# MetaFormer block: attention mixing, then a top-2 mixture-of-experts feed-forward

A Trainium2 kernel in raw Bass, and a series of changes to it. Each change is traced through the code, then its result is given.

The kernel normalises 2048 tokens, mixes them by softmax attention, routes each token to two of eight experts and adds the gated expert outputs back. GpSimd scatters token rows into `xs` by expert. The vector engine turns the expert counts into a `table` of 39 subtiles in phases, so that early pairs of subtiles run while later blocks are still being routed. The sync engine reads `table` and loads rows and weights, and the tensor, scalar and vector engines run each of the 20 pairs through three `up`, `silu`, `multiply` and `down` steps. GpSimd then scatters the gated results to `ys`. All order across engines comes from counted semaphores, and rings such as `x_in`, `weights`, `hid` and `y_out` are reused behind waits on their consumers.

## The inputs

The reference program's inputs, by name, type and shape:

~~~text
x: float32 [8, 64, 16, 16]
L0_conv_w_kq: float32 [32, 64]
L0_conv_b_kq: float32 [32]
L0_conv_w_v: float32 [32, 64]
L0_conv_b_v: float32 [32]
L0_conv_w_o: float32 [64, 32]
L0_conv_b_o: float32 [64]
L0_ffn_router_w: float32 [8, 64]
L0_ffn_w1: float32 [8, 682, 64]
L0_ffn_w2: float32 [8, 64, 682]
L0_ffn_w3: float32 [8, 682, 64]
~~~

## The kernel

This version passes the check below. Parts that the changes do not touch are left out, as marked.

~~~python
from contextlib import ExitStack
import concourse.bass as bass
from concourse import mybir
F32 = mybir.dt.float32
F32R = mybir.dt.float32r
BF16 = mybir.dt.bfloat16
I32 = mybir.dt.int32
U32 = mybir.dt.uint32
ALU = mybir.AluOpType
ACT = mybir.ActivationFunctionType
AX = mybir.AxisListType
B, C, N = 8, 64, 256
CK = 32
E, H = 8, 682
K_TOP = 2
P = 128
TILES = B * N // P
BLK = 512
NBLK = B * N // BLK
TPB = BLK // P
BPB = BLK // N
EPS = (1e-6, 1e-5)
SUB = P
HALVES = 2
PAIR = HALVES * SUB
CAP = B * N
NS = E + (K_TOP * CAP - 1) // SUB
NT = -(-NS // HALVES)
MOST = CAP // SUB
KNOWN = (2, 3, NBLK)
PHASES = len(KNOWN)
OPENED = (0, 8, 16, NS)
assert all(OPENED[p + 1] <= -(-(K_TOP * BLK * KNOWN[p] - E * (SUB - 1)) // SUB) for p in range(PHASES - 1))
RW = C + 2
ID, GATE = C, C + 1
CHUNKS = -(-H // P)
HP = CHUNKS * P
WW = HP + CHUNKS * C
STEPS = CHUNKS // 2
PARK = K_TOP * CAP
YROWS = PARK + NS * SUB
WSLOTS = 8
XRING = 8
RING = 4
HRING = 2 * STEPS
def metaformer(nc, x_tok, projections, value_output, b_o, experts, xs, ys, out):
    with ExitStack() as ctx:
        def sb(name, shape, dt=F32):
            return ctx.enter_context(nc.sbuf_tensor(name, shape, dt))
        def sem(name):
            return ctx.enter_context(nc.semaphore(name))
        bank = [ctx.enter_context(nc.psum_tensor(f"bank{i}", [P, BLK], F32)) for i in range(8)]
        ident = sb("ident", [P, P])
        neg_half = sb("neg_half", [P, TILES])
        ones_row = sb("ones_row", [1, P])
        before = sb("before", [P, P], BF16)
        ones = sb("ones", [P, P], BF16)
        order = sb("order", [P, E])
        base = sb("base", [P, E])
        steps_sub = sb("steps_sub", [P, MOST])
        upto = sb("upto", [P, E, E])
        slot_at = sb("slot_at", [P, NS])
        slot_no = sb("slot_no", [P, 1])
        y_row = sb("y_row", [P, NS], I32)
        weights = sb("weights", [P, WSLOTS, WW])
        proj = sb("proj", [P, CK + E + 1])
        wk = sb("wk", [P, P // CK, CK], F32R)
# ... lines 68 to 73 left out
        xn = sb("xn", [P, TILES, 2, C])
        rows = sb("rows", [P, TILES, K_TOP, RW])
        parts = sb("parts", [P, 2, TILES, 6])
        moments = sb("moments", [P, 2, TILES, 2])
# ... lines 78 to 91 left out
        index8 = sb("index8", [P, TPB, E], U32)
        chosen = sb("chosen", [P, TILES, K_TOP, E])
        taken = sb("taken", [P, NBLK, TPB, E], BF16)
        in_block = sb("in_block", [P, E])
        carry = sb("carry", [P, NBLK + 1, E], BF16)
        place = sb("place", [P, TPB, K_TOP, E])
        pos = sb("pos", [P, NBLK, TPB * K_TOP], I32)
        shift = sb("shift", [P, TILES, E])
        expo = sb("expo", [P, TILES, E])
# ... lines 101 to 110 left out
        left = sb("left", [P, E])
        passed = sb("passed", [P, NS, E - 1])
        starts = sb("starts", [P, NS, E - 1])
        owner = sb("owner", [P, NS])
        first = sb("first", [P, NS])
        of_owner = sb("of_owner", [P, NS, E])
        starts_e = sb("starts_e", [P, NS, E])
        owned = sb("owned", [P, NS])
        row_at = sb("row_at", [P, NS])
        limit = sb("limit", [P, NS])
        table = sb("table", [P, 2, NS], I32)
        keep = sb("keep", [P, NS], I32)
        zeros = sb("zeros", [P, E * CAP * RW // (NBLK * P)])
        x_in = sb("x_in", [P, XRING, HALVES, RW])
        x_pairs = sb("x_pairs", [P, 2, HALVES, 2, C])
        x_cols = sb("x_cols", [P, 2, PAIR])
        act_sb = sb("act_sb", [P, 3, BLK])
        hid = sb("hid", [P, HRING, BLK])
        y_cols = sb("y_cols", [P, 2, P])
        y_out = sb("y_out", [P, RING, HALVES, C])
        y_in = sb("y_in", [P, TILES, K_TOP, C])
        total_y = sb("total_y", [P, TILES, C])
        result = sb("result", [P, B, P])
# ... lines 134 to 167 left out
        zeros_made, xs_cleared = sem("zeros_made"), sem("xs_cleared")
        dispatched = [sem(f"dispatched{p}") for p in range(PHASES)]
        counted, counts_ready = sem("counted"), sem("counts_ready")
        keep_ready, table_ready = sem("keep_ready"), sem("table_ready")
        w_loaded = [sem(f"w_loaded{i}") for i in range(WSLOTS)]
        x_in_loaded = [sem(f"x_in_loaded{i}") for i in range(XRING)]
        x_paired, y_row_ready = sem("x_paired"), sem("y_row_ready")
        x_turned, x_cols_ready = sem("x_turned"), sem("x_cols_ready")
        h1_done, h3_done = sem("h1_done"), sem("h3_done")
        silu_done, hid_done, hid_used = sem("silu_done"), sem("hid_done"), sem("hid_used")
        y_copied, y_turned, gated = sem("y_copied"), sem("y_turned"), sem("gated")
        y_scattered = [sem(f"y_scattered{i}") for i in range(RING)]
        y_loaded = [sem(f"y_loaded{q}") for q in range(NBLK)]
        pair_added, summed = sem("pair_added"), sem("summed")
        result_turned, result_ready = sem("result_turned"), sem("result_ready")
        stored = sem("stored")
        S_BANK, PT_BANK, O_BANK, U_BANK = bank[0:2], bank[2:4], bank[4], bank[5]
        T_BANK, K_BANK = bank[6], bank[7]
        H1_BANK, H3_BANK, Y_BANK, X_BANK, R_BANK = bank[0:2], bank[2:5], bank[5], bank[6], bank[7]
        CONST_DMAS = 3
        TABLES = 9 + PHASES
        PER_TILE = 16 * HALVES
        def halves(i):
            return range(min(HALVES, NS - HALVES * i))
        def live(i, columns):
            n = len(halves(i))
            return columns.rearrange("p (c q) -> p c q", q=PAIR)[:, :, 0:n * SUB]
        def tiles(k):
            return slice(TPB * k, TPB * (k + 1))
        def phase_of(k):
            return next(p for p in range(PHASES) if k < KNOWN[p])
        def pairs_of(p):
            return range(-(-OPENED[p] // HALVES), -(-OPENED[p + 1] // HALVES))
        block = ctx.enter_context(nc.Block())
        @block.sync
        def _(sp):
            own = (tiles(0), slice(TPB, TILES))
            sp.dma_start(x_sb[:, own[0], :], x_tok[:, own[0], :]).then_inc(x_loaded[0], 16)
            sp.dma_start(proj[:], projections).then_inc(consts_loaded, 16)
            sp.dma_start(vo[:], value_output).then_inc(consts_loaded, 16)
            sp.dma_start(bo[:], b_o).then_inc(consts_loaded, 16)
            sp.dma_start(x_sb[:, own[1], :], x_tok[:, own[1], :]).then_inc(x_loaded[1], 16)
            sp.wait_ge(zeros_made, 1)
            for q in range(NBLK):
                sp.dma_start(xs[E * CAP // NBLK * q:E * CAP // NBLK * (q + 1), :].rearrange("(p r) c -> p (r c)", p=P),
                             zeros[:]).then_inc(xs_cleared, 16)
            def load_weights(i, owners):
                if i >= WSLOTS // HALVES:
                    sp.wait_ge(hid_used, STEPS * (i - WSLOTS // HALVES + 1))
                for h in halves(i):
                    s = (HALVES * i + h) % WSLOTS
                    sp.dma_start(weights[:, s, :], experts[bass.ds(owners[h], 1)].rearrange("o p c -> p (o c)")
                                 ).then_inc(w_loaded[s], 16)
            for p in range(PHASES):
                blocks = KNOWN[p] - (KNOWN[p - 1] if p else 0)
                sp.wait_ge(table_ready, p + 1)
                for i in pairs_of(p):
                    owners = [sp.value_load(table[0:1, 0, HALVES * i + h:HALVES * i + h + 1],
                                            min_val=0, max_val=E - 1) for h in halves(i)]
                    at = [sp.value_load(table[0:1, 1, HALVES * i + h:HALVES * i + h + 1],
                                        min_val=0, max_val=E * CAP - SUB) for h in halves(i)]
                    if p == 0:
                        load_weights(i, owners)
                    if i == pairs_of(p)[0]:
                        sp.wait_ge(dispatched[p], 16 * TPB * K_TOP * blocks)
                    if i >= XRING:
                        sp.wait_ge(gated, i - XRING + 1)
                    for h in halves(i):
                        sp.dma_start(x_in[:, i % XRING, h, :], xs[bass.ds(at[h], SUB), :]).then_inc(x_in_loaded[i % XRING], 16)
                    if p > 0:
                        load_weights(i, owners)
            for r in range(RING):
                sp.wait_ge(y_scattered[r], 16 * sum(len(halves(i)) for i in range(r, NT, RING)))
            by_token = ys[0:PARK, :].rearrange("(p t k) c -> p t k c", t=TILES, k=K_TOP)
            for q in range(NBLK):
                sp.dma_start(y_in[:, tiles(q), :, :], by_token[:, tiles(q), :, :]).then_inc(y_loaded[q], 16)
            for q in range(NBLK):
                sp.wait_ge(result_ready, q + 1)
                for h in range(2):
                    sp.dma_start(out[:, BPB * q:BPB * (q + 1), P * h:P * (h + 1)],
                                 result[C * h:C * (h + 1), BPB * q:BPB * (q + 1), :]).then_inc(stored, 16)
            sp.wait_ge(stored, 16 * 2 * NBLK)
        @block.gpsimd
        def _(pool):
            nc.gpsimd.memset(ident[:], 0.0).then_inc(ident_zeroed, 1)
            nc.gpsimd.memset(neg_half[:], -0.5).then_inc(consts_made, 1)
            nc.gpsimd.memset(zeros[:], 0.0).then_inc(zeros_made, 1)
            pool.wait_ge(ident_zeroed, 1)
            nc.gpsimd.affine_select(out=ident[:], in_=ident[:], compare_op=ALU.not_equal, fill=1.0, base=0,
                                    pattern=[[-1, P]], channel_multiplier=1).then_inc(consts_made, 1)
            def inverse_deviation(norm, k):
                pool.wait_ge(moments_ready, NBLK * norm + k + 1)
                nc.gpsimd.tensor_scalar(variance[:, norm, tiles(k)], moments[:, norm, tiles(k), 1], EPS[norm], None,
                                        ALU.add).then_inc(variance_ready, 1)
                pool.wait_ge(variance_ready, NBLK * norm + k + 1)
                nc.gpsimd.tensor_tensor(rstd[:, norm, tiles(k)], variance[:, norm, tiles(k)], neg_half[:, tiles(k)],
                                        ALU.pow).then_inc(rstd_ready, 1)
            def count_up(dst, pattern, start, per_partition):
                nc.gpsimd.iota(dst, pattern=pattern, base=start, channel_multiplier=per_partition,
                               allow_small_or_imprecise_dtypes=True).then_inc(tables_made, 1)
            def scatter_rows(k):
                pool.wait_ge(pos_ready, k + 1)
                pool.wait_ge(gates_ready, k + 1)
                pool.wait_ge(tn_ready, k + 1)
                if k == 0:
                    pool.wait_ge(xs_cleared, 16 * NBLK)
                for t in range(TPB):
                    for c in range(K_TOP):
                        at = K_TOP * t + c
                        nc.gpsimd.indirect_dma_start(
                            xs, bass.IndirectOffsetOnAxis(ap=pos[:, k, at:at + 1], axis=0),
                            rows[:, TPB * k + t, c, :], None).then_inc(dispatched[phase_of(k)], 16)
            inverse_deviation(0, 0)
            inverse_deviation(0, 1)
            pool.wait_ge(bias_copied, 1)
            nc.gpsimd.tensor_tensor(x_bias[:], x_sb[:], bias[:].unsqueeze(1).to_broadcast([P, TILES, C]),
                                    ALU.add).then_inc(bias_added, 1)
            for k in range(2, NBLK):
                inverse_deviation(0, k)
            nc.gpsimd.memset(ones[:], 1.0).then_inc(ones_made, 1)
            nc.gpsimd.memset(upto[:], 1.0).then_inc(ones_made, 1)
            count_up(order[:], [[1, E]], 0, 0)
            count_up(carry[:, 0, :], [[CAP // P, E]], 0, 0)
            count_up(rows[:].bitcast(I32)[:, :, :, ID], [[K_TOP, TILES], [1, K_TOP]], 0, TILES * K_TOP)
            pool.wait_ge(ones_made, 2)
            nc.gpsimd.affine_select(out=before[:], in_=ones[:], compare_op=ALU.is_gt, fill=0.0, base=0,
                                    pattern=[[1, P]], channel_multiplier=-1).then_inc(tables_made, 1)
            count_up(base[:], [[CAP, E]], 0, 0)
            count_up(steps_sub[:], [[SUB, MOST]], SUB, 0)
            for p in range(PHASES):
                count_up(slot_at[:, OPENED[p]:OPENED[p + 1]], [[SUB, OPENED[p + 1] - OPENED[p]]], 0, 0)
            count_up(slot_no[:], [[1, 1]], 0, 1)
            count_up(y_row[:], [[SUB, NS]], PARK, 1)
            nc.gpsimd.affine_select(out=upto[:], in_=upto[:], compare_op=ALU.is_ge, fill=0.0, base=0,
                                    pattern=[[1, E], [-1, E]], channel_multiplier=0).then_inc(tables_made, 1)
            inverse_deviation(1, 0)
            inverse_deviation(1, 1)
            inverse_deviation(1, 2)
            scatter_rows(0)
            inverse_deviation(1, 3)
            for k in range(1, NBLK):
                scatter_rows(k)
            for i in range(NT):
                pool.wait_ge(gated, i + 1)
                pool.wait_ge(y_row_ready, i + 1)
                for h in halves(i):
                    nc.gpsimd.indirect_dma_start(
                        ys, bass.IndirectOffsetOnAxis(ap=y_row[:, HALVES * i + h:HALVES * i + h + 1], axis=0),
                        y_out[:, i % RING, h, :], None).then_inc(y_scattered[i % RING], 16)
        @block.scalar
        def _(act):
            def x_high(k):
                act.wait_ge(xT_done, k + 1)
                nc.scalar.copy(x_hi[:, k, :], T_BANK[:]).then_inc(x_hi_ready, 1)
            def kq_high(k):
                act.wait_ge(kq_done, k + 1)
                if k >= 2:
                    act.wait_ge(sim_done, BPB * (k - 1))
                nc.scalar.activation(kq_left[:, k % 2, :], K_BANK[:], ACT.Identity, bias=bk).then_inc(kq_hi_ready, 1)
            def kq_stack(k):
                act.wait_ge(kq_hi_ready, k + 1)
                for part in (slice(0, CK), slice(2 * CK, 3 * CK)):
                    nc.scalar.copy(kq_right[part, k % 2, :], kq_left[0:CK, k % 2, :]).then_inc(kq_stacked[0], 1)
            def u_copy(k):
                act.wait_ge(u_done, k + 1)
                nc.scalar.copy(u_sb[:, tiles(k), 0:C],
                               U_BANK[:, 0:TPB * C].rearrange("p (t c) -> p t c", c=C)).then_inc(u_copied, 1)
            def exponentials(b):
                act.wait_ge(max_ready, b + 1)
                if b >= 2:
                    act.wait_ge(probsT_done, b - 1)
                for i in range(2):
                    nc.scalar.activation(probs[:, b % 2, i, :], S_BANK[b % 2][:, N * i:N * (i + 1)], ACT.Exp,
                                         bias=neg_max[:, b, i:i + 1]).then_inc(probs_ready, 1)
            def probsT_copy(b):
                act.wait_ge(probsT_done, b + 1)
                if b >= 2:
                    act.wait_ge(attn_done, b - 1)
                nc.scalar.copy(probsT[:, b % 2, :, :], PT_BANK[b % 2][:]).then_inc(probsT_copied[1], 1)
            def t_copy(k):
                act.wait_ge(tnT_done, k + 1)
                if k >= 2:
                    act.wait_ge(logits_done, k - 1)
                nc.scalar.copy(t_cols[:, k % 2, :], T_BANK[0:C, :]).then_inc(t_cols_ready, 1)
            def gate_exponents(k):
                act.wait_ge(shifted, k + 1)
                nc.scalar.activation(expo[:, tiles(k), :], shift[:, tiles(k), :], ACT.Exp).then_inc(exponents, 1)
            x_high(0)
            act.wait_ge(consts_loaded, 16 * CONST_DMAS)
            kq_high(0)
            u_copy(0)
# ... lines 359 to 369 left out
                if k + 1 < NBLK:
                    exponentials(BPB * (k + 1))
                    exponentials(BPB * (k + 1) + 1)
                if k + 2 < NBLK:
                    x_high(k + 2)
                    kq_high(k + 2)
                    u_copy(k + 2)
                    kq_stack(k + 2)
                if k >= 2:
                    gate_exponents(k - 2)
                if k >= 1:
                    t_copy(k - 1)
            t_copy(NBLK - 1)
            gate_exponents(NBLK - 2)
            gate_exponents(NBLK - 1)
            nc.scalar.preload_act_table(ACT.Silu)
            def columns(i):
                act.wait_ge(x_turned, i + 1)
                if i >= 2:
                    act.wait_ge(h3_done, STEPS * (i - 1))
                n = SUB * len(halves(i))
                nc.scalar.copy(x_cols[:, i % 2, 0:n], X_BANK[:, 0:n]).then_inc(x_cols_ready, 1)
            def silu(g):
                act.wait_ge(h1_done, g + 1)
                if g >= 3:
                    act.wait_ge(hid_done, g - 2)
                i = g // STEPS
                nc.scalar.activation(live(i, act_sb[:, g % 3, :]), live(i, H1_BANK[g % 2][:]), ACT.Silu
                                     ).then_inc(silu_done, 1)
            def y_copy(i):
                act.wait_ge(hid_used, STEPS * (i + 1))
                if i >= 2:
                    act.wait_ge(y_turned, i - 1)
                n = C * len(halves(i))
                nc.scalar.copy(y_cols[0:n, i % 2, :], Y_BANK[0:n, 0:P]).then_inc(y_copied, 1)
            columns(0)
            for i in range(NT):
                if i >= 2:
                    y_copy(i - 2)
                silu(STEPS * i)
                silu(STEPS * i + 1)
                if i + 1 < NT:
                    columns(i + 1)
                silu(STEPS * i + 2)
            y_copy(NT - 2)
            y_copy(NT - 1)
            for q in range(NBLK):
                act.wait_ge(result_turned, q + 1)
                nc.scalar.copy(result[:, BPB * q:BPB * (q + 1), :],
                               bank[q][:, 0:BPB * P].rearrange("p (b n) -> p b n", n=P)).then_inc(result_ready, 1)
        @block.vector
        def _(dve):
            steps = [0]
            def chain(ins):
                steps[0] += 1
                ins.then_inc(dve_step, 1)
                dve.wait_ge(dve_step, steps[0])
            def statistics(norm, k, src):
                for t in range(TPB * k, TPB * (k + 1)):
                    ins = nc.vector.bn_stats(parts[:, norm, t, :], src[:, t, :])
                chain(ins)
                for t in range(TPB * k, TPB * (k + 1)):
                    ins = nc.vector.bn_aggr(moments[:, norm, t, :], parts[:, norm, t, :])
                ins.then_inc(moments_ready, 1)
            def normalise_x(k):
                dve.wait_ge(rstd_ready, k + 1)
                for t in range(TPB * k, TPB * (k + 1)):
                    ins = nc.vector.tensor_scalar(xn[:, t, :, :], x_sb[:, t:t + 1, :].to_broadcast([P, 2, C]), moments[:, 0, t, 0:1],
                                                  rstd[:, 0, t:t + 1], ALU.subtract, ALU.mult)
                ins.then_inc(xn_ready, 1)
            def t_statistics(k):
                dve.wait_ge(t_ready, TPB * (k + 1))
                statistics(1, k, t_sb)
            def normalise_t(k):
                dve.wait_ge(rstd_ready, NBLK + k + 1)
                for t in range(TPB * k, TPB * (k + 1)):
                    ins = nc.vector.tensor_scalar(rows[:, t, :, 0:C], t_sb[:, t:t + 1, :].to_broadcast([P, K_TOP, C]),
                                                  moments[:, 1, t, 0:1], rstd[:, 1, t:t + 1],
                                                  ALU.subtract, ALU.mult)
                ins.then_inc(tn_ready, 1)
            def x_low(k):
                dve.wait_ge(x_hi_ready, k + 1)
                nc.vector.tensor_tensor(x_lo[:, k, :], T_BANK[:], x_hi[:, k, :].bitcast(F32),
                                        ALU.subtract).then_inc(x_lo_ready, 1)
# ... lines 454 to 465 left out
            def row_max(b):
                dve.wait_ge(sim_done, b + 1)
                nc.vector.tensor_reduce(neg_max[:, b, :], S_BANK[b % 2][:].rearrange("p (i n) -> p i n", n=N),
                                        AX.X, ALU.max, negate=True).then_inc(max_ready, 1)
            def probsT_copy(b):
                dve.wait_ge(probsT_done, b + 1)
                if b >= 2:
                    dve.wait_ge(attn_done, b - 1)
                nc.vector.tensor_copy(probsT[:, b % 2, :, :], PT_BANK[b % 2][:].rearrange("p (j n) -> p j n", n=N)
                                      ).then_inc(probsT_copied[0], 1)
            def residual(b):
                at = (b % BPB) * 2 * (C + 1)
                o = O_BANK[:, at:at + 2 * (C + 1)].rearrange("p (i c) -> p i c", c=C + 1)
                dve.wait_ge(attn_done, BPB * (b // BPB + 1))
                if b == 0:
# ... lines 481 to 515 left out
            def weigh(k):
                dve.wait_ge(exponents, k + 1)
                chain(nc.vector.tensor_reduce(total[:, tiles(k)], expo[:, tiles(k), :], AX.X, ALU.add))
                chain(nc.vector.scalar_tensor_tensor(out=share[:, tiles(k)], in0=total[:, tiles(k)], scalar=1e-9,
                                                     in1=expo[:, tiles(k), 1], op0=ALU.mult, op1=ALU.add))
                chain(nc.vector.tensor_tensor(share[:, tiles(k)], share[:, tiles(k)], expo[:, tiles(k), 0], ALU.add))
                chain(nc.vector.reciprocal(share[:, tiles(k)], share[:, tiles(k)]))
                nc.vector.tensor_tensor(rows[:, tiles(k), :, GATE], expo[:, tiles(k), 0:K_TOP],
                                        share[:, tiles(k)].unsqueeze(2).to_broadcast([P, TPB, K_TOP]),
                                        ALU.mult).then_inc(gates_ready, 1)
# ... lines 526 to 538 left out
            def count(p, sums):
                nc.vector.tensor_tensor(taken_by[:, p, :], sums, base[:], ALU.subtract).then_inc(counts_ready, 1)
            def subtiles_of_experts(p):
                dve.wait_ge(counts_ready, p + 1)
                last = p == PHASES - 1
                dims = [P, E, MOST]
                chain(nc.vector.scalar_tensor_tensor(out=over[:], in0=taken_by[:, p, :].unsqueeze(2).to_broadcast(dims),
                                                     scalar=float(SUB - 1) if last else 0.0,
                                                     in1=steps_sub[:].unsqueeze(1).to_broadcast(dims),
                                                     op0=ALU.add, op1=ALU.is_ge))
                chain(nc.vector.tensor_reduce(full[:], over[:], AX.X, ALU.add))
                if p > 0:
                    chain(nc.vector.tensor_tensor(full[:], full[:], used[:, p - 1, :], ALU.subtract))
                chain(nc.vector.tensor_tensor(upto_full[:], upto[:], full[:].unsqueeze(1).to_broadcast([P, E, E]),
                                              ALU.mult))
                chain(nc.vector.tensor_reduce(ends[:], upto_full[:], AX.X, ALU.add))
            def owners_of_slots(p):
                own = slice(OPENED[p], OPENED[p + 1])
                n = OPENED[p + 1] - OPENED[p]
                chain(nc.vector.tensor_scalar(given[:], ends[:], float(SUB), None, ALU.mult))
                end = given[:, 0:E - 1].unsqueeze(1).to_broadcast([P, n, E - 1])
                chain(nc.vector.tensor_tensor(passed[:, own, :], slot_at[:, own].unsqueeze(2).to_broadcast([P, n, E - 1]),
                                              end, ALU.is_ge))
                chain(nc.vector.tensor_reduce(owner[:, own], passed[:, own, :], AX.X, ALU.add))
                nc.vector.tensor_copy(table[:, 0, own], owner[:, own]).then_inc(dve_step, 1)
                steps[0] += 1
                chain(nc.vector.tensor_tensor(starts[:, own, :], passed[:, own, :], end, ALU.mult))
                chain(nc.vector.tensor_reduce(first[:, own], starts[:, own, :], AX.X, ALU.max))
                chain(nc.vector.tensor_tensor(row_at[:, own], slot_at[:, own], first[:, own], ALU.subtract))
            def rows_of_slots(p):
                own = slice(OPENED[p], OPENED[p + 1])
                n = OPENED[p + 1] - OPENED[p]
                all_e = [P, n, E]
                if p == 0:
                    nc.vector.scalar_tensor_tensor(out=table[:, 1, own], in0=owner[:, own], scalar=float(CAP),
                                                   in1=row_at[:, own], op0=ALU.mult, op1=ALU.add).then_inc(table_ready, 1)
                    return
                chain(nc.vector.scalar_tensor_tensor(out=begin[:], in0=used[:, p - 1, :], scalar=float(SUB), in1=base[:],
                                                     op0=ALU.mult, op1=ALU.add))
                chain(nc.vector.tensor_tensor(of_owner[:, own, :], order[:].unsqueeze(1).to_broadcast(all_e),
                                              owner[:, own].unsqueeze(2).to_broadcast(all_e), ALU.is_equal))
                chain(nc.vector.tensor_tensor(starts_e[:, own, :], of_owner[:, own, :],
                                              begin[:].unsqueeze(1).to_broadcast(all_e), ALU.mult))
                chain(nc.vector.tensor_reduce(owned[:, own], starts_e[:, own, :], AX.X, ALU.add))
                chain(nc.vector.tensor_tensor(owned[:, own], owned[:, own], row_at[:, own], ALU.add))
                nc.vector.tensor_scalar(table[:, 1, own], owned[:, own], float(E * CAP - SUB), None, ALU.min
                                        ).then_inc(table_ready, 1)
            def used_up(p):
                chain(nc.vector.tensor_scalar(given[:], ends[:], float(OPENED[p + 1] - OPENED[p]), None, ALU.min))
                before_ = slice(0, E - 1)
                if p == 0:
                    chain(nc.vector.tensor_copy(used[:, p, :], given[:]))
                else:
                    chain(nc.vector.tensor_tensor(used[:, p, :], used[:, p - 1, :], given[:], ALU.add))
                chain(nc.vector.tensor_tensor(used[:, p, 1:], used[:, p, 1:], given[:, before_], ALU.subtract))
            def occupancy(p):
                own = slice(OPENED[p], OPENED[p + 1])
                n = OPENED[p + 1] - OPENED[p]
                all_e = [P, n, E]
                chain(nc.vector.scalar_tensor_tensor(out=left[:], in0=used[:, p - 1, :], scalar=-float(SUB),
                                                     in1=taken_by[:, p, :], op0=ALU.mult, op1=ALU.add))
                chain(nc.vector.tensor_tensor(of_owner[:, own, :], of_owner[:, own, :],
                                              left[:].unsqueeze(1).to_broadcast(all_e), ALU.mult))
                chain(nc.vector.tensor_reduce(owned[:, own], of_owner[:, own, :], AX.X, ALU.add))
                chain(nc.vector.tensor_tensor(limit[:, own], owned[:, own], row_at[:, own], ALU.subtract))
                nc.vector.tensor_tensor(keep[:, own], limit[:, own], slot_no[:].to_broadcast([P, n]), ALU.is_gt
                                        ).then_inc(keep_ready, 1)
# ... lines 606 to 659 left out
            positions(NBLK - 2)
            subtiles_of_experts(0)
            owners_of_slots(0)
            rows_of_slots(0)
            choose(NBLK - 1)
            weigh(NBLK - 1)
# ... lines 666 to 668 left out
            def pair_up(i):
                slot, n = i % XRING, len(halves(i))
                dve.wait_ge(x_in_loaded[slot], PER_TILE * (i // XRING) + 16 * n)
                if i >= 2:
                    dve.wait_ge(x_turned, i - 1)
                nc.vector.tensor_copy(x_pairs[:, i % 2, 0:n, :, :], x_in[:, slot, 0:n, 0:C].unsqueeze(2)
                                      .to_broadcast([P, n, 2, C])).then_inc(x_paired, 1)
                own = slice(HALVES * i, HALVES * i + n)
                ids = x_in[:, slot, 0:n, ID].bitcast(I32)
                if own.stop <= OPENED[PHASES - 1]:
                    nc.vector.tensor_copy(y_row[:, own], ids).then_inc(y_row_ready, 1)
                else:
                    dve.wait_ge(keep_ready, 1)
                    nc.vector.copy_predicated(y_row[:, own], keep[:, own], ids).then_inc(y_row_ready, 1)
            def multiply(g):
                dve.wait_ge(silu_done, g + 1)
                dve.wait_ge(h3_done, g + 1)
                if g >= HRING:
                    dve.wait_ge(hid_used, g - HRING + 1)
                i = g // STEPS
                nc.vector.tensor_tensor(live(i, hid[:, g % HRING, :]), live(i, H3_BANK[g % 3][:]),
                                        live(i, act_sb[:, g % 3, :]), ALU.mult).then_inc(hid_done, 1)
            def gate(i):
                dve.wait_ge(y_turned, i + 1)
                if i >= RING:
                    dve.wait_ge(y_scattered[i % RING], PER_TILE * (i // RING))
                n = len(halves(i))
                nc.vector.tensor_tensor(y_out[:, i % RING, 0:n, :],
                                        R_BANK[:, 0:C * n].rearrange("p (h c) -> p h c", c=C),
                                        x_in[:, i % XRING, 0:n, GATE:GATE + 1].to_broadcast([P, n, C]),
                                        ALU.mult).then_inc(gated, 1)
            def tables_between(i, s):
                if (i, s) == (0, 0):
                    used_up(0)
                    subtiles_of_experts(1)
                elif (i, s) == (0, 1):
                    owners_of_slots(1)
                elif (i, s) == (1, 0):
                    rows_of_slots(1)
                elif (i, s) == (1, 2):
                    used_up(1)
                elif (i, s) == (2, 1):
                    subtiles_of_experts(2)
                elif (i, s) == (3, 0):
                    owners_of_slots(2)
                elif (i, s) == (4, 0):
                    rows_of_slots(2)
                elif (i, s) == (5, 0):
                    occupancy(2)
            pair_up(0)
            pair_up(1)
            for i in range(NT):
                for s in range(STEPS):
                    multiply(STEPS * i + s)
                    if s == 0 and i + 2 < NT:
                        pair_up(i + 2)
                    tables_between(i, s)
                if i >= 2:
                    gate(i - 2)
            gate(NT - 2)
            gate(NT - 1)
            for q in range(NBLK):
                dve.wait_ge(y_loaded[q], 16)
                nc.vector.tensor_tensor(total_y[:, tiles(q), :], y_in[:, tiles(q), 0, :], y_in[:, tiles(q), 1, :],
                                        ALU.add).then_inc(pair_added, 1)
                dve.wait_ge(pair_added, q + 1)
                nc.vector.tensor_tensor(total_y[:, tiles(q), :], total_y[:, tiles(q), :], t_sb[:, tiles(q), :],
                                        ALU.add).then_inc(summed, 1)
        @block.tensor
        def _(pe):
            def transpose_x(k):
                pe.wait_ge(xn_ready, k + 1)
                if k >= 1:
                    pe.wait_ge(x_lo_ready, k)
                for t in range(TPB):
                    ins = nc.tensor.transpose(T_BANK[:, P * t:P * (t + 1)], xn[:, TPB * k + t, :, :], ident[:])
                ins.then_inc(xT_done, 1)
            def key_query(k):
                pe.wait_ge(x_hi_ready, k + 1)
                if k >= 1:
                    pe.wait_ge(kq_lo_ready, k)
                nc.tensor.matmul(K_BANK[:], wk[:], x_hi[:, k, :], start=True, stop=False)
                pe.wait_ge(x_lo_ready, k + 1)
                nc.tensor.matmul(K_BANK[:], wk[:], x_lo[:, k, :], start=False, stop=True).then_inc(kq_done, 1)
            def value_out(k):
                if k >= 1:
                    pe.wait_ge(u_copied, k)
                for t in range(TPB):
                    for part, ends_ in ((x_hi, (True, False)), (x_lo, (False, True))):
                        ins = nc.tensor.matmul(U_BANK[:, C * t:C * (t + 1)], part[:, k, P * t:P * (t + 1)],
                                               wu[:], start=ends_[0], stop=ends_[1])
                ins.then_inc(u_done, 1)
# ... lines 761 to 771 left out
            def transpose_probs(b):
                pe.wait_ge(probs_ready, 2 * (b + 1))
                if b >= 2:
                    pe.wait_ge(probsT_copied[b % 2], b // 2)
                for i in range(2):
                    for j in range(2):
                        ins = nc.tensor.transpose(PT_BANK[b % 2][:, N * j + P * i:N * j + P * (i + 1)],
                                                  probs[:, b % 2, i, P * j:P * (j + 1)], ident[:])
                ins.then_inc(probsT_done, 1)
            def attend(b):
                at = (b % BPB) * 2 * (C + 1)
                pe.wait_ge(probsT_copied[b % 2], b // 2 + 1)
                pe.wait_ge(u_copied, b // BPB + 1)
                if b >= 2:
                    pe.wait_ge(t_ready, TPB * (b // BPB))
                for i in range(2):
                    for j in range(2):
                        ins = nc.tensor.matmul(O_BANK[:, at + (C + 1) * i:at + (C + 1) * (i + 1)],
                                               probsT[:, b % 2, j, P * i:P * (i + 1)], u_sb[:, 2 * b + j, :],
                                               start=(j == 0), stop=(j == 1))
                ins.then_inc(attn_done, 1)
            def transpose_t(k):
                pe.wait_ge(tn_ready, k + 1)
                pe.wait_ge(x_lo_ready, NBLK)
                if k >= 1:
                    pe.wait_ge(t_cols_ready, k)
                for t in range(TPB):
                    ins = nc.tensor.transpose(T_BANK[0:C, P * t:P * (t + 1)], rows[:, TPB * k + t, 0, 0:C], ident[:])
                ins.then_inc(tnT_done, 1)
            def route(k):
                pe.wait_ge(t_cols_ready, k + 1)
                pe.wait_ge(u_copied, NBLK)
                if k >= 1:
                    pe.wait_ge(logits_read, k)
                for t in range(TPB):
                    ins = nc.tensor.matmul(U_BANK[:, E * t:E * (t + 1)], t_cols[:, k % 2, P * t:P * (t + 1)],
                                           proj[0:C, CK:CK + E], start=True, stop=True)
                ins.then_inc(logits_done, 1)
            def rank(k):
# ... lines 811 to 817 left out
                for t in range(TPB - 1):
                    nc.tensor.matmul(K_BANK[:, E * (t + 1):TPB * E], ones[:],
                                     taken[:, k, t:t + 1, :].to_broadcast([P, TPB - 1 - t, E]),
                                     start=False, stop=False)
                if k in KNOWN:
                    nc.tensor.matmul(K_BANK[:, TPB * E:(TPB + 1) * E], ones[:], carry[:, k, :], start=False, stop=False)
                nc.tensor.matmul(K_BANK[:, 0:TPB * E], ones[:], carry[:, k:k + 1, :].to_broadcast([P, TPB, E]),
# ... lines 825 to 870 left out
            def turn_x(i):
                pe.wait_ge(x_paired, i + 1)
                if i == 0:
                    pe.wait_ge(t_cols_ready, NBLK)
                else:
                    pe.wait_ge(x_cols_ready, i)
                for h in halves(i):
                    ins = nc.tensor.transpose(X_BANK[:, P * h:P * (h + 1)], x_pairs[:, i % 2, h, :, :], ident[:])
                ins.then_inc(x_turned, 1)
            def up(g):
                i, s = divmod(g, STEPS)
                if s == 0:
                    pe.wait_ge(x_cols_ready, i + 1)
                    for h in halves(i):
                        j = HALVES * i + h
                        pe.wait_ge(w_loaded[j % WSLOTS], 16 * (j // WSLOTS + 1))
                if g >= 2:
                    pe.wait_ge(silu_done, g - 1)
                if g >= 3:
                    pe.wait_ge(hid_done, g - 2)
                for half in range(2):
                    at = P * (2 * s + half)
                    for h in halves(i):
# ... lines 894 to 898 left out
                        second_ = nc.tensor.matmul(H3_BANK[g % 3][:, dst], weights[C:P, slot, at:at + P],
                                                   x_cols[C:P, i % 2, src], start=True, stop=True)
                first_.then_inc(h1_done, 1)
                second_.then_inc(h3_done, 1)
            def down(g):
# ... lines 904 to 907 left out
                for half in range(2):
                    chunk = 2 * s + half
                    at = HP + C * chunk
                    for h in halves(i):
                        slot = (HALVES * i + h) % WSLOTS
                        src = slice(PAIR * half + SUB * h, PAIR * half + SUB * (h + 1))
                        ins = nc.tensor.matmul(Y_BANK[C * h:C * (h + 1), 0:P], weights[:, slot, at:at + C],
                                               hid[:, g % HRING, src], start=(chunk == 0), stop=(chunk == CHUNKS - 1))
                ins.then_inc(hid_used, 1)
            def turn_y(i):
                pe.wait_ge(y_copied, i + 1)
                if i >= 1:
                    pe.wait_ge(gated, i)
                n = C * len(halves(i))
                nc.tensor.transpose(R_BANK[:, 0:n], y_cols[0:n, i % 2, :], ident[0:n, 0:n]).then_inc(y_turned, 1)
# ... lines 923 to 925 left out
            for i in range(NT + 2):
# ... lines 927 to 938 left out
                if i >= NT:
                    turn_y(i - 2)
            pe.wait_ge(hid_done, STEPS * NT)
            for q in range(NBLK):
                pe.wait_ge(summed, q + 1)
# ... lines 944 to 947 left out
def kernel(**inputs):
# ... lines 949 to 958 left out
    arrays = {
        "x_tok": a["x"].reshape(B, C, N // P, P).transpose(3, 0, 2, 1).reshape(P, TILES, C),
        "projections": np.concatenate([np.tile(a["L0_conv_w_kq"].T, (2, 1)), np.tile(a["L0_ffn_router_w"].T, (2, 1)),
                                       np.tile(a["L0_conv_b_kq"], P // CK)[:, None]], axis=1),
# ... lines 963 to 969 left out
    args = [nc.dram_tensor(k, v.shape, F32, kind="ExternalInput").ap() for k, v in arrays.items()]
    out = nc.dram_tensor("out", (B, C, N), F32, kind="ExternalOutput").ap()
    xs = nc.dram_tensor("xs", (E * CAP, RW), F32).ap()
    ys = nc.dram_tensor("ys", (YROWS, C), F32).ap()
# ... lines 974 to 977 left out
~~~

## The check

Each version is built for the chip and then run in the instruction-level simulator with its race detector on. The run must end, and the outputs must be finite and agree with the reference within bounds. A version can fail by a data race (a PSUM bank conflict among them), a semaphore race, a deadlock, NaN or inf, wrong values, a read of memory that it has not written, or a refusal by the build. The simulator fills memory that was never written with NaN and refuses most reads of bytes that still belong to an earlier tile.

## Change 1, to the kernel above

This one passes the check and is taken as given; a later change starts from it.

~~~diff
--- before.py
+++ after.py
@@ -196,6 +196,16 @@
             return slice(TPB * k, TPB * (k + 1))
         def phase_of(k):
             return next(p for p in range(PHASES) if k < KNOWN[p])
+        def load_weights(engine, i, owners):
+            if i >= WSLOTS // HALVES:
+                engine.wait_ge(hid_used, STEPS * (i - WSLOTS // HALVES + 1))
+            for h in halves(i):
+                s = (HALVES * i + h) % WSLOTS
+                engine.dma_start(weights[:, s, :], experts[bass.ds(owners[h], 1)].rearrange("o p c -> p (o c)")
+                                 ).then_inc(w_loaded[s], 16)
+        def owners_of(engine, i):
+            return [engine.value_load(table[0:1, 0, HALVES * i + h:HALVES * i + h + 1], min_val=0, max_val=E - 1)
+                    for h in halves(i)]
         def pairs_of(p):
             return range(-(-OPENED[p] // HALVES), -(-OPENED[p + 1] // HALVES))
         block = ctx.enter_context(nc.Block())
~~~

## Change 2, to the kernel above

This one passes the check and is taken as given; a later change starts from it.

~~~diff
--- before.py
+++ after.py
@@ -27,9 +27,9 @@
 NS = E + (K_TOP * CAP - 1) // SUB
 NT = -(-NS // HALVES)
 MOST = CAP // SUB
-KNOWN = (2, 3, NBLK)
+KNOWN = (2, NBLK)
 PHASES = len(KNOWN)
-OPENED = (0, 8, 16, NS)
+OPENED = (0, 8, NS)
 assert all(OPENED[p + 1] <= -(-(K_TOP * BLK * KNOWN[p] - E * (SUB - 1)) // SUB) for p in range(PHASES - 1))
 RW = C + 2
 ID, GATE = C, C + 1
@@ -706,15 +706,7 @@
                 elif (i, s) == (1, 0):
                     rows_of_slots(1)
                 elif (i, s) == (1, 2):
-                    used_up(1)
-                elif (i, s) == (2, 1):
-                    subtiles_of_experts(2)
-                elif (i, s) == (3, 0):
-                    owners_of_slots(2)
-                elif (i, s) == (4, 0):
-                    rows_of_slots(2)
-                elif (i, s) == (5, 0):
-                    occupancy(2)
+                    occupancy(1)
             pair_up(0)
             pair_up(1)
             for i in range(NT):
~~~

## Change 3, on top of change 1

~~~diff
--- before.py
+++ after.py
@@ -41,7 +41,10 @@
 YROWS = PARK + NS * SUB
 WSLOTS = 8
 XRING = 8
-RING = 4
+FROM_ACT = 2
+RING = 8
+X_SHARE = (4, 4, 4, 4)
+assert sum(X_SHARE) == TPB * K_TOP * (NBLK - KNOWN[0]) and sum(X_SHARE[:2]) == TPB * K_TOP * (KNOWN[1] - KNOWN[0])
 HRING = 2 * STEPS
 def metaformer(nc, x_tok, projections, value_output, b_o, experts, xs, ys, out):
     with ExitStack() as ctx:
@@ -221,31 +224,20 @@
             for q in range(NBLK):
                 sp.dma_start(xs[E * CAP // NBLK * q:E * CAP // NBLK * (q + 1), :].rearrange("(p r) c -> p (r c)", p=P),
                              zeros[:]).then_inc(xs_cleared, 16)
-            def load_weights(i, owners):
-                if i >= WSLOTS // HALVES:
-                    sp.wait_ge(hid_used, STEPS * (i - WSLOTS // HALVES + 1))
-                for h in halves(i):
-                    s = (HALVES * i + h) % WSLOTS
-                    sp.dma_start(weights[:, s, :], experts[bass.ds(owners[h], 1)].rearrange("o p c -> p (o c)")
-                                 ).then_inc(w_loaded[s], 16)
             for p in range(PHASES):
                 blocks = KNOWN[p] - (KNOWN[p - 1] if p else 0)
                 sp.wait_ge(table_ready, p + 1)
                 for i in pairs_of(p):
-                    owners = [sp.value_load(table[0:1, 0, HALVES * i + h:HALVES * i + h + 1],
-                                            min_val=0, max_val=E - 1) for h in halves(i)]
                     at = [sp.value_load(table[0:1, 1, HALVES * i + h:HALVES * i + h + 1],
                                         min_val=0, max_val=E * CAP - SUB) for h in halves(i)]
-                    if p == 0:
-                        load_weights(i, owners)
                     if i == pairs_of(p)[0]:
                         sp.wait_ge(dispatched[p], 16 * TPB * K_TOP * blocks)
                     if i >= XRING:
                         sp.wait_ge(gated, i - XRING + 1)
                     for h in halves(i):
                         sp.dma_start(x_in[:, i % XRING, h, :], xs[bass.ds(at[h], SUB), :]).then_inc(x_in_loaded[i % XRING], 16)
-                    if p > 0:
-                        load_weights(i, owners)
+                    if i >= FROM_ACT:
+                        load_weights(sp, i, owners_of(sp, i))
             for r in range(RING):
                 sp.wait_ge(y_scattered[r], 16 * sum(len(halves(i)) for i in range(r, NT, RING)))
             by_token = ys[0:PARK, :].rearrange("(p t k) c -> p t k c", t=TILES, k=K_TOP)
@@ -275,18 +267,27 @@
             def count_up(dst, pattern, start, per_partition):
                 nc.gpsimd.iota(dst, pattern=pattern, base=start, channel_multiplier=per_partition,
                                allow_small_or_imprecise_dtypes=True).then_inc(tables_made, 1)
-            def scatter_rows(k):
+            def rows_wait(k):
                 pool.wait_ge(pos_ready, k + 1)
                 pool.wait_ge(gates_ready, k + 1)
                 pool.wait_ge(tn_ready, k + 1)
                 if k == 0:
                     pool.wait_ge(xs_cleared, 16 * NBLK)
-                for t in range(TPB):
-                    for c in range(K_TOP):
-                        at = K_TOP * t + c
-                        nc.gpsimd.indirect_dma_start(
-                            xs, bass.IndirectOffsetOnAxis(ap=pos[:, k, at:at + 1], axis=0),
-                            rows[:, TPB * k + t, c, :], None).then_inc(dispatched[phase_of(k)], 16)
+            def scatter_row(n):
+                k, at = divmod(n, TPB * K_TOP)
+                if at == 0:
+                    rows_wait(k)
+                nc.gpsimd.indirect_dma_start(
+                    xs, bass.IndirectOffsetOnAxis(ap=pos[:, k, at:at + 1], axis=0),
+                    rows[:, TPB * k + at // K_TOP, at % K_TOP, :], None).then_inc(dispatched[phase_of(k)], 16)
+            def scatter_result(j):
+                i, h = divmod(j, HALVES)
+                if h == 0:
+                    pool.wait_ge(gated, i + 1)
+                    pool.wait_ge(y_row_ready, i + 1)
+                nc.gpsimd.indirect_dma_start(
+                    ys, bass.IndirectOffsetOnAxis(ap=y_row[:, j:j + 1], axis=0),
+                    y_out[:, i % RING, h, :], None).then_inc(y_scattered[i % RING], 16)
             inverse_deviation(0, 0)
             inverse_deviation(0, 1)
             pool.wait_ge(bias_copied, 1)
@@ -313,17 +314,24 @@
             inverse_deviation(1, 0)
             inverse_deviation(1, 1)
             inverse_deviation(1, 2)
-            scatter_rows(0)
+            rows_done, results_done = TPB * K_TOP * KNOWN[0], 0
+            for n in range(TPB * K_TOP):
+                scatter_row(n)
             inverse_deviation(1, 3)
-            for k in range(1, NBLK):
-                scatter_rows(k)
+            for n in range(TPB * K_TOP, rows_done):
+                scatter_row(n)
             for i in range(NT):
-                pool.wait_ge(gated, i + 1)
-                pool.wait_ge(y_row_ready, i + 1)
-                for h in halves(i):
-                    nc.gpsimd.indirect_dma_start(
-                        ys, bass.IndirectOffsetOnAxis(ap=y_row[:, HALVES * i + h:HALVES * i + h + 1], axis=0),
-                        y_out[:, i % RING, h, :], None).then_inc(y_scattered[i % RING], 16)
+                pool.wait_ge(h1_done, STEPS * i + 1)
+                if i < len(X_SHARE):
+                    for n in range(X_SHARE[i]):
+                        scatter_row(rows_done)
+                        rows_done += 1
+                for n in range(0 if i < len(X_SHARE) else 2 * HALVES):
+                    if results_done < HALVES * (i - 1):
+                        scatter_result(results_done)
+                        results_done += 1
+            for j in range(results_done, NS):
+                scatter_result(j)
         @block.scalar
         def _(act):
             def x_high(k):
@@ -392,6 +400,9 @@
             t_copy(NBLK - 1)
             gate_exponents(NBLK - 2)
             gate_exponents(NBLK - 1)
+            act.wait_ge(table_ready, 1)
+            for i in range(FROM_ACT):
+                load_weights(act, i, owners_of(act, i))
             nc.scalar.preload_act_table(ACT.Silu)
             def columns(i):
                 act.wait_ge(x_turned, i + 1)
~~~

The change issues the first two pairs' weight loads from the scalar engine, deepens `RING` to 8, and paces GpSimd's remaining row scatters and then its result scatters by `h1_done`. Two things are to be checked: whether each `h1_done` wait on GpSimd can be met without rows that GpSimd has still to scatter, and whether `gate` reuses a `y_out` slot only after its earlier scatter completes.

`scatter_row` issues 32 rows. Rows 0 to 15 precede the pair loop and bring `dispatched[0]` to 256, all that pairs 0 to 3 await. Steps 0 and 1 issue rows 16 to 23 for pairs 4 to 7, steps 2 and 3 rows 24 to 31 for pairs 8 to 19. Step i first waits for `h1_done` 3i + 1, the first `up` of pair i. Of the multiplies, that `up` depends only on those below 3i, which follow `pair_up` of pair i + 1 at the furthest. `columns(i + 1)` comes after `silu(STEPS * i + 1)`, so no later pair's `turn_x` precedes it. Steps 0 to 2 thus need pairs up to 3 at the furthest, and step 3 up to pair 4 at the furthest, whose rows are already issued. Every `h1_done` wait can be met. The scalar engine's wait for `table_ready` 1 is met by `rows_of_slots(0)`, which stands ahead of `pair_up(0)` on the vector queue.

From pair 8, `gate` waits for `PER_TILE * (i // RING)` on slot `i % RING`: 32 for pairs 8 to 15, 64 for 16 to 19. Each full pair adds 32, and pair i's own scatters come after `gated`, so the count means pair i - 8 has landed. GpSimd issues that scatter by step i - 4, while `gate(i)` stands in vector iteration i + 2 or, for pairs 18 and 19, after the loop.

Verdict: it passes the check.

Result: the version passed the check.

## Change 4, to the kernel above

~~~diff
--- before.py
+++ after.py
@@ -697,24 +697,6 @@
                                         R_BANK[:, 0:C * n].rearrange("p (h c) -> p h c", c=C),
                                         x_in[:, i % XRING, 0:n, GATE:GATE + 1].to_broadcast([P, n, C]),
                                         ALU.mult).then_inc(gated, 1)
-            def tables_between(i, s):
-                if (i, s) == (0, 0):
-                    used_up(0)
-                    subtiles_of_experts(1)
-                elif (i, s) == (0, 1):
-                    owners_of_slots(1)
-                elif (i, s) == (1, 0):
-                    rows_of_slots(1)
-                elif (i, s) == (1, 2):
-                    used_up(1)
-                elif (i, s) == (2, 1):
-                    subtiles_of_experts(2)
-                elif (i, s) == (3, 0):
-                    owners_of_slots(2)
-                elif (i, s) == (4, 0):
-                    rows_of_slots(2)
-                elif (i, s) == (5, 0):
-                    occupancy(2)
             pair_up(0)
             pair_up(1)
             for i in range(NT):
@@ -722,7 +704,19 @@
                     multiply(STEPS * i + s)
                     if s == 0 and i + 2 < NT:
                         pair_up(i + 2)
-                    tables_between(i, s)
+                if i == 0:
+                    used_up(0)
+                    subtiles_of_experts(1)
+                    owners_of_slots(1)
+                    rows_of_slots(1)
+                elif i == 1:
+                    used_up(1)
+                    subtiles_of_experts(2)
+                    owners_of_slots(2)
+                elif i == 2:
+                    rows_of_slots(2)
+                elif i == 3:
+                    occupancy(2)
                 if i >= 2:
                     gate(i - 2)
             gate(NT - 2)
~~~

The change deletes `tables_between` and runs the later phases' table work after each pair's `STEPS` multiplies, grouped by `i` alone. Two things are to be checked: whether `table_ready` and `keep_ready` rise before the `pair_up` calls that depend on them, and whether `ends`, `given` and `of_owner` are each read before a later table step overwrites them.

`pair_up(i + 2)` runs at `s == 0` of iteration i. Pair 4, the first of phase 1, is therefore paired in iteration 2, and pair 8, the first whose `own.stop` exceeds 16, in iteration 6. `rows_of_slots(1)` now runs in iteration 0, `rows_of_slots(2)` in iteration 2 and `occupancy(2)` in iteration 3, so `table_ready` reaches 2 and 3 and `keep_ready` 1 ahead of those calls. The table steps wait only for `dve_step` and `counts_ready`. No line from `pair_up(0)` on calls `count`, so all its additions to `counts_ready` stand earlier in the same queue.

`ends` is written by `subtiles_of_experts(p)` and read by `owners_of_slots(p)` and `used_up(p)`. `used_up(0)` precedes `subtiles_of_experts(1)`, and both `owners_of_slots(1)` and `used_up(1)` precede `subtiles_of_experts(2)`. `given` is rewritten at the start of `owners_of_slots` and `used_up`, and is read only inside them. `rows_of_slots(2)` forms `starts_e` from `of_owner` before `occupancy(2)` scales slots 16 to 38 in place. `chain` waits for each of these writes before the next step reads.

Verdict: it passes the check.

Result: the version passed the check.

## Change 5, on top of change 2

~~~diff
--- before.py
+++ after.py
@@ -705,7 +705,7 @@
                     owners_of_slots(1)
                 elif (i, s) == (1, 0):
                     rows_of_slots(1)
-                elif (i, s) == (1, 2):
+                elif (i, s) == (2, 0):
                     occupancy(1)
             pair_up(0)
             pair_up(1)
~~~

The change moves the call to `occupancy(1)` in `tables_between` from step `(1, 2)` to step `(2, 0)`. Two things are to be checked: whether `keep_ready` is raised ahead of the first `pair_up` on the vector engine that waits for it, and whether `of_owner`, `row_at` and `used` still hold the values `occupancy(1)` needs at its new position.

With `OPENED` at `(0, 8, NS)`, `pair_up` takes its `keep_ready` branch once `own.stop` exceeds 8, which is first at pair 4. The loop calls `pair_up(i + 2)` at `s == 0`, between `multiply(STEPS * i + s)` and `tables_between(i, s)`. In iteration 2 the vector order is therefore the multiply of group 6, `pair_up(4)`, then `occupancy(1)`. `keep_ready` has one adder, the last instruction of `occupancy`, and is 0 when `dve.wait_ge(keep_ready, 1)` is reached. The Trainium skill, "TensorE: Matmul & The Clock Gate", gives DVE a strict FIFO, so the only adder is queued behind its own waiter.

`used[:, 0, :]` was written at `(0, 0)`, `row_at` at `(0, 1)` and `of_owner` at `(1, 0)`. Nothing from `(1, 2)` to `(2, 0)` writes them, so the operands hold, but `occupancy(1)` never starts.

Seven multiplies leave `hid_done` at 7, so `up` for group 10 never sees 8 and `silu` for group 10 never sees `h1_done` 11. `gate(0)` ends iteration 2 and is not reached, so GpSimd waits for `gated` 1 without end.

Verdict: it deadlocks.

Result: the version deadlocked.

~~~text
DeadlockException: Deadlock detected!
simulate(): machine quiescent with 43 timeline(s) still parked — deadlock:
  core 0 I-1374: parked on SemWait { wait: SyncWait { sync_type: semaphore, id: 184, ant_name: Some("gated"), wait_mode: sem_ge_imm, wait_value: Some(1), wait_reg: None }, receive_overhead_ns: 8 }
  core 0 I-1673: parked on SemWait { wait: SyncWait { sync_type: semaphore, id: 177, ant_name: Some("h1_done"), wait_mode: sem_ge_imm, wait_value: Some(11), wait_reg: None }, receive_overhead_ns: 4 }
  core 0 I-2405: parked on SemWait { wait: SyncWait { sync_type: semaphore, id: 155, ant_name: Some("keep_ready"), wait_mode: sem_ge_imm, wait_value: Some(1), wait_reg: None }, receive_overhead_ns: 7 }
[cut]
~~~

## Change 6, to the kernel above

~~~diff
--- before.py
+++ after.py
@@ -722,7 +722,19 @@
                     multiply(STEPS * i + s)
                     if s == 0 and i + 2 < NT:
                         pair_up(i + 2)
-                    tables_between(i, s)
+                if i == 0:
+                    used_up(0)
+                    subtiles_of_experts(1)
+                    owners_of_slots(1)
+                    rows_of_slots(1)
+                elif i == 1:
+                    used_up(1)
+                    subtiles_of_experts(2)
+                    owners_of_slots(2)
+                elif i == 2:
+                    rows_of_slots(2)
+                elif i == 3:
+                    occupancy(2)
                 if i >= 2:
                     gate(i - 2)
             gate(NT - 2)
~~~

The change replaces the per-step call to `tables_between` with table work run once after each pair's multiplies, and keeps the function's definition uncalled. Two things are to be checked: whether each phase's `table_ready` and the final `keep_ready` precede the `pair_up` calls needing them, and whether every table function runs exactly once, in an order preserving `ends`, `used` and `of_owner` for their readers.

The sync engine awaits `table_ready` 1, 2 and 3, and only `rows_of_slots` adds to it. `rows_of_slots(0)` stands before the pair loop; the calls for phases 1 and 2 now stand in iterations 0 and 2. Pair 4 needs phase 1 and is paired in iteration 2, pair 8 needs phase 2 and is paired in iteration 6. `occupancy(2)` runs in iteration 3, three iterations before `pair_up(8)` first waits for `keep_ready`. Each increment therefore lies ahead of its dependent `pair_up` in the vector queue. The `counts_ready` waits rest on `count`, which no line from `pair_up(0)` on calls.

The diff removes the only call of `tables_between(i, s)`, so its body issues nothing. The new branches hold `used_up` for 0 and 1, and `subtiles_of_experts`, `owners_of_slots` and `rows_of_slots` for 1 and 2, once each. `used_up(0)` reads phase 0's `ends` before `subtiles_of_experts(1)` replaces it, and `used_up(1)` reads phase 1's before `subtiles_of_experts(2)`. `used[:, 0, :]` is ready for the phase 1 steps and `used[:, 1, :]` for the phase 2 steps. `occupancy(2)` rescales `of_owner` only after `rows_of_slots(2)` has consumed it. `chain` orders every such write and read.

Verdict: it passes the check.

Result: the version passed the check.
